# A change to a kernel

A Trainium2 kernel in raw Bass. Each change is traced through the code before it is run; then its result is given, and at the end why.

## The inputs

From the reference program:

~~~python
kernel_name = 'mk_gnn_resnorm_d2_gnn_r8_77a32c'
~~~

The reference program's inputs, by name, type and shape:

~~~text
x: float32 [6250, 128]
src: int32 [200000]
dst: int32 [200000]
edge_attr_128: float32 [200000, 128]
L0_gnn_msg_W1: float32 [384, 128]
L0_gnn_msg_b1: float32 [128]
L0_gnn_msg_W2: float32 [128, 128]
L0_gnn_msg_b2: float32 [128]
L0_gnn_upd_W1: float32 [256, 128]
L0_gnn_upd_b1: float32 [128]
L0_gnn_upd_W2: float32 [128, 128]
L0_gnn_upd_b2: float32 [128]
L0_gnn_ln_gamma: float32 [128]
L0_gnn_ln_beta: float32 [128]
L1_gnn_W1: float32 [256, 128]
L1_gnn_b1: float32 [128]
L1_gnn_W2: float32 [128, 128]
L1_gnn_b2: float32 [128]
~~~

## The kernel

This version passes the check below. Parts that the changes do not touch are left out, as marked.

~~~python
import numpy as np
import concourse.bass as bass
from concourse import mybir
from contextlib import ExitStack
F32, BF16, F16, I32 = mybir.dt.float32, mybir.dt.bfloat16, mybir.dt.float16, mybir.dt.int32
ALU = mybir.AluOpType
ACT = mybir.ActivationFunctionType
AX = mybir.AxisListType
N_NODES, N_EDGES, D = 6250, 200000, 128
P = 128
QT, GQ = 4, 7
GT = QT * GQ
GE = GT * P
GROUPS = -(-N_EDGES // GE)
TILES = GROUPS * GT
QUADS = GROUPS * GQ
EP = TILES * P
NB = -(-N_NODES // P)
NP_ = NB * P
NW = NP_ + P
# ... lines 21 to 25 left out
ROFF = [A2 * sum(w for _, w in WIN[:j]) for j in range(QT)]
RCOLS = ROFF[-1] + A2 * WIN[-1][1]
GW = 120
WN = 40
LR, LC = 3, 44
KR = 5
NLO = [max(0, 16 * q - 10) for q in range(GQ)]
KQ = 3 * WN
CQ, RE = 2, 3
CE = CQ * QT * P
UB, LAST_B = 4, 46
SLACK = 40
U_LEN = 9
VB, RA, RT, LEAD, AHEAD = 14, 4, 12, 4, 10
NQ = -(-(-(-N_EDGES // P)) // QT)
FULL = -(-N_EDGES // P)
LASTQ = P - W0
CLEARED = 96
CH = 7
CHUNKS = NB // CH
PARTS = [(0, 13), (13, 25), (25, 37), (37, NB)]
CN = CH * P
HN = CN // 2
SW = D + 1
SWP = 132
EPS = 1e-5
SKIP = 8192
def plan_units():
    units, lo = [], 0
    while lo < LAST_B:
        hi = min(lo + UB, LAST_B)
        units.append((lo, hi, -(-(P * hi + SLACK) // 112) * GQ + 1))
        lo = hi
    return units + [(LAST_B, NB, QUADS)]
def plan_visits(units):
# ... lines 61 to 77 stand in the diff
VISITS = plan_visits(UNITS)
LAST_UNITS = [(lo, min(lo + UB, NB)) for lo in range(0, NB, UB)]
def plan_last():
    at = []
    for lo, hi in LAST_UNITS:
        s = max(s for s, d, b0, b1 in VISITS if 112 * d - SLACK < P * hi) + 2
        at.append(max(s, at[-1] + 1 if at else 0))
    return at
LAST_AT = plan_last()
# ... lines 87 to 93 stand in the diff
    for i, (s, d, lo, hi) in enumerate(VISITS):
        r = i % RA
        if s >= QUADS + LEAD:
            r, late = late % RT, late + 1
        slots.append(r)
        before.append(used[r][-1] if r in used else None)
        used.setdefault(r, []).append(i)
        rounds.append(len(used[r]))
    return slots, before, rounds
SLOT, BEFORE, ROUND = plan_slots()
# ... lines 104 to 110 stand in the diff
def changes_of_sums():
    n, at = 0, {}
    for s in range(ENDQ):
# ... lines 114 to 122 stand in the diff
    return at
CHANGE = changes_of_sums()
def bass_gnn_two_layers(nc, x_nm, xT, eT, src_pt, dst_pt, src_row, dst_row, dst_first, dst_last,
                        mW1, mb1, mW2, mb2, uW1, ub1, uW2, ub2, gamma, beta, W1, b1, W2, b2, out,
                        force_general=False):
    def dram(name, shape, dt):
        return nc.dram_tensor(name, shape, dt).ap()
    P_d = dram("P_d", (NP_, D), F32)
    Q_d = dram("Q_d", (NW, 3 * D), BF16)
    rel_d = dram("rel_d", (EP,), BF16)
    A_d = dram("A_d", (GROUPS, P, NB * P), BF16)
    acc_d = dram("acc_d", (NW, SWP), F32)
    x1_d = dram("x1_d", (NP_, D), F32)
    x1T_d = dram("x1T_d", (P, NP_), F32)
    deg_d = dram("deg_d", (NP_,), F32)
    rdeg_d = dram("rdeg_d", (NP_,), F32)
    with ExitStack() as top:
        def sem(name, ctx=top):
            return ctx.enter_context(nc.semaphore(name))
        def sb(name, shape, dt=F32, ctx=top):
            return ctx.enter_context(nc.sbuf_tensor(name, shape, dt))
        sumT = sb("sumT", [P, NW])
        deg = sb("deg", [P, NW])
        flag = sb("flag", [1, 1], I32)
        offs = sb("offs", [1, QUADS], I32)
        gbase = sb("gbase", [1, GROUPS], I32)
        ident = sb("ident", [P, P])
        identb = sb("identb", [P, P], BF16)
        zrow = sb("zrow", [1, 2 * P], BF16)
        onesb = sb("onesb", [P, P], BF16)
        pid_i, pid, pidq = sb("pid_i", [P, 1], I32), sb("pid", [P, 1]), sb("pidq", [P, GQ])
        iota = sb("iota", [P, P], F16)
        iotaL = sb("iotaL", [P, LR, LC + 2], F16)
        iotaN = sb("iotaN", [P, GQ, KR, WN // KR + 2], F16)
        iotaK = [sb(f"iotaK{j}", [P, KR, A2 * w // KR + 2], F16) for j, (w0, w) in enumerate(WIN)]
# ... lines 158 to 181 left out
def run_parts(nc, builders, prefixes, sem, v):
    parts = []
    for build, prefix in zip(builders, prefixes):
        with ExitStack() as ctx:
            parts.append(build(nc, ctx, sem, lambda n, s, d=F32: ctx.enter_context(nc.sbuf_tensor(prefix + n, s, d)), v))
            v = {**v, **parts[-1]}
    with nc.Block() as block:
        @block.sync
        def _(sp):
            for part in parts:
                part["sync"](sp)
        @block.tensor
        def _(pe):
            for part in parts:
                part["tensor"](pe)
        @block.scalar
        def _(act):
            for part in parts:
                part["scalar"](act)
        @block.gpsimd
        def _(pool):
            for part in parts:
                part["gpsimd"](pool)
        @block.vector
        def _(dve):
            for part in parts:
                part["vector"](dve)
    return parts[-1]
def build_prepare(nc, ctx, sem, sb, v):
# ... lines 211 to 221 left out
    RP, RC = 2 * GROUPS, GE // 2
    R_i, RB_i, relR = sb("R_i", [RP, RC + 1], I32), sb("RB_i", [RP, 1], I32), sb("relR", [RP, RC], BF16)
    falls = sb("falls", [RP, RC], BF16)
    F_i, L_i = sb("F_i", [GROUPS, GT + 1], I32), sb("L_i", [GROUPS, GT], I32)
    F1_i = sb("F1_i", [1, TILES], I32)
    dF, dL = sb("dF", [GROUPS, GT]), sb("dL", [GROUPS, GT])
    bad = sb("bad", [GROUPS, 6, GT])
# ... lines 229 to 231 left out
    orow = sb("orow", [1, QUADS])
# ... lines 233 to 236 left out
    ps_p, ps_q = ([ctx.enter_context(nc.psum_tensor(f"ps_{n}{i}", [P, 8, D], F32)) for i in range(2)] for n in "pq")
# ... lines 238 to 247 left out
    def sync(sp):
# ... lines 249 to 254 left out
        for k in range(2):
            sp.dma_start(R_i[k * GROUPS:(k + 1) * GROUPS, :],
                         bass.AP(rows.tensor, rows.offset + k * RC, [[GE, GROUPS], [1, RC + 1]])).then_inc(r_in, 16)
# ... lines 258 to 266 left out
        for c in range(CHUNKS):
# ... lines 268 to 275 left out
            if c == 3:
                sp.wait_ge(rel_ready, 1)
                for k in range(2):
                    sp.dma_start(rel_d.rearrange("(g k c) -> k g c", k=2, c=RC)[k], relR[k * GROUPS:(k + 1) * GROUPS, :]).then_inc(st_r, 16)
# ... lines 280 to 283 left out
    def gpsimd(pool):
        pool.iota(pid_i[:], [[0, 1]], base=0, channel_multiplier=1).then_inc(made, 1)
        pool.iota(iota[:], [[1, P]], base=0, channel_multiplier=0, allow_small_or_imprecise_dtypes=True).then_inc(made, 1)
# ... lines 287 to 292 left out
        pool.iota(first_i[:], [[0, 1]], base=0, channel_multiplier=GE * N_NODES // N_EDGES).then_inc(made, 1)
# ... lines 294 to 296 left out
        pool.iota(iotaL[:, :, 0:LC], [[LC, LR], [1, LC]], base=0, **wide)
        for q in range(GQ):
            pool.iota(iotaN[:, q, :, 0:WN // KR], [[WN // KR, KR], [1, WN // KR]], base=NLO[q], **wide)
        for t, (w0, w) in zip(iotaK, WIN):
            n = A2 * w // KR
            pool.iota(t[:, :, 0:n], [[n, KR], [1, n]], base=w0, **wide).then_inc(made, 1)
        pool.wait_ge(made, 10)
        for m in (ident, identb):
            pool.affine_select(out=m[:], in_=m[:], compare_op=ALU.not_equal, fill=1.0, base=0,
                               pattern=[[-1, P]], channel_multiplier=1).then_inc(made, 1)
        pool.wait_ge(s_in, 16)
        for c in range(GT):
            q, t = divmod(c, QT)
            pool.indirect_dma_start(v["gath"][:, q, t * D:(t + 1) * D], None, v["x_nm"],
                                    bass.IndirectOffsetOnAxis(ap=v["src_i"][0][:, c:c + 1], axis=0)).then_inc(v["g_in"][q], 16)
    def tensor(pe):
        pe.wait_ge(w_in, 16)
        def table(c, half):
            ps, done, free = ((ps_p, p_mm, p_out), (ps_q, q_mm, qf_out))[half]
# ... lines 316 to 321 left out
            last.then_inc(done, 1)
# ... lines 323 to 340 left out
    def scalar(act):
        act.dma_start(v["src_i"][0][:], v["src_pt"][:, 0:GT]).then_inc(s_in, 16)
        firsts, lasts = v["dst_first"], v["dst_last"]
        with nc.allow_non_contiguous_dma(reason="one word for each group"):
            for k in range(2):
                act.dma_start(RB_i[k * GROUPS:(k + 1) * GROUPS, :],
                              firsts[0:TILES].rearrange("(g t) -> g t", t=GT)[:, 0:1]).then_inc(r_in, 16)
        act.dma_start(F_i[:], bass.AP(firsts.tensor, firsts.offset, [[GT, GROUPS], [1, GT + 1]])).then_inc(t_in, 16)
# ... lines 349 to 380 left out
    def vector(dve):
# ... lines 382 to 386 left out
        V = nc.vector
# ... lines 388 to 390 left out
        def checks():
# ... lines 392 to 398 left out
            Fq = q3(F)[:, :, 0:1].broadcast_to([GROUPS, GQ, QT])
            V.tensor_tensor(q3(dF[:]), q3(F), Fq, ALU.subtract)
            link(V.tensor_tensor(q3(dL[:]), q3(L_i[:]), Fq, ALU.subtract))
            for j, (w0, w) in enumerate(WIN):
# ... lines 403 to 407 left out
            V.tensor_tensor(dF[:, 0:GQ], off, F_i[:, 0:1].broadcast_to([GROUPS, GQ]), ALU.subtract)
            dve.wait_ge(made, 6)
            V.tensor_tensor(dF[:, GQ:GQ + 1], F_i[:, 0:1], first_i[0:GROUPS, :], ALU.subtract)
# ... lines 411 to 413 left out
            V.tensor_tensor(dL[:, 2 * GQ:3 * GQ], q3(L_i[:])[:, :, QT - 1], F_i[:, 0:1].broadcast_to([GROUPS, GQ]),
# ... lines 415 to 421 left out
            V.tensor_scalar(bad[:, 4, 0:1], dL[:, GQ:GQ + 1], float(GW - 1), None, ALU.is_gt)
            V.tensor_scalar(bad[:, 4, 3:4], dF[:, GQ:GQ + 1], float(SLACK), None, ALU.is_gt)
            V.tensor_scalar(bad[:, 4, 4:5], dF[:, GQ:GQ + 1], float(-SLACK), None, ALU.is_lt)
            V.tensor_scalar(bad[:, 4, 1:2], dF[:, GQ - 1:GQ], float(LASTQ), None, ALU.is_gt)
            link(V.tensor_scalar(bad[:, 4, 2:3], dF[:, GQ - 1:GQ], float(CLEARED - W0), None, ALU.is_lt))
            V.reduce_sum(bad1[0:GROUPS, 1:2], bad[:].rearrange("p a t -> p (a t)"), AX.X).then_inc(bad_ready, 1)
            F1 = F1_i[:].rearrange("p (g q t) -> p g q t", q=GQ, t=QT)[:, :, :, 0]
            link(V.tensor_tensor(orow[:].rearrange("p (g q) -> p g q", q=GQ), F1,
                                 F1[:, :, 0:1].broadcast_to([1, GROUPS, GQ]), ALU.subtract))
# ... lines 431 to 438 left out
        V.memset(v["sumT"][:], 0.0)
# ... lines 440 to 481 left out
def build_edges(nc, ctx, sem, sb, v):
# ... lines 483 to 485 left out
    sumT, deg, eps_col, ones_row = v["sumT"], v["deg"], v["eps_col"], v["ones_row"]
# ... lines 487 to 492 left out
    ps_l1 = [ctx.enter_context(nc.psum_tensor(f"ps_l1{k}", [P, 512], F32)) for k in range(2)]
    ps_u = ctx.enter_context(nc.psum_tensor("ps_u", [P, 512], F32))
    l1_mm = sem("l1_mm")
    u_xT_in, u_hidden, u_silu, u_out, u_scaled, u_skip, u_sum, u_sd, u_rs, u_x1, u_hi, u_lo, u_tr, u_xT = (
        sem(f"un_{n}") for n in ("xT_in", "hidden", "silu", "out", "scaled", "skip", "sum", "sd", "rs", "x1", "hi", "lo",
                                 "tr", "xT"))
    u_dv, x1_out, x1T_out = sem("un_parts"), sem("x1_out"), sem("x1T_out")
    either = iter((l1_mm, u_xT_in, u_hidden, u_silu, u_out, u_scaled, u_skip, u_sum, u_sd, u_rs, u_x1, u_hi, u_lo, u_tr, u_xT,
# ... lines 501 to 504 left out
    x1h = sb("x1h", [P, NB, 2, D], F16)
# ... lines 506 to 518 left out
    A_v = [sb(f"A_v{r}", [P, VB * P], BF16) for r in range(RA)]
# ... lines 520 to 527 left out
    low = [sb(f"low{k}", [P, GT]) for k in range(2)]
    edgeN = [sb(f"edgeN{k}", [P, QT, WN]) for k in range(2)]
    farN = sb("farN", [P, QT, WN])
    edgeB = [sb(f"edgeB{k}", [P, QT, WN], BF16) for k in range(2)]
    edgeL = [sb(f"edgeL{k}", [P, QT, LR * LC], BF16) for k in range(2)]
    edgeK = [sb(f"edgeK{k}", [P, RCOLS], BF16) for k in range(2)]
    pre = [sb(f"pre{k}", [P, QT * D]) for k in range(2)]
    h = [sb(f"h{k}", [P, QT, D]) for k in range(2)]
    counts = [sb(f"counts{k}", [P, A2, P], BF16) for k in range(2)]
    carry = [sb(f"carry{k}", [P, A2], BF16) for k in range(2)]
    A_v += [edgeK[k][:, 0:VB * P] for k in range(2)]
    A_v += [counts[k][:].rearrange("p a d -> p (a d)")[:, j * VB * P:(j + 1) * VB * P] for k in range(2) for j in range(3)]
    xT_l, x_l = [gath[:, i, :] for i in range(3)], [gath[:, 3 + i, :] for i in range(3)]
    hT_l, z_l = pre, [t[:, 0:UB * D] for t in eT_c]
    ps_h, ps_y = ps_pre, [ps_cnt[:, k, :] for k in range(2)]
    w1, w2, b1_sb, b2bc = v["w1"], v["w2"], v["b1_sb"], v["b2bc"]
    zrow, onesb = v["zrow"], v["onesb"]
    e_in, i_in, r_in = v["e_in"], v["i_in"], v["r_in"]
    s_in = [sem(f"s_in{k}") for k in range(2)]
    q_in = [sem(f"q_in{k}") for k in range(2)]
    c_out = [sem(f"c_out{k}") for k in range(2)]
    prepared = sem("prepared")
    turn_mm, turned = sem("turn_mm"), sem("turned")
    nodes = sem("nodes")
    onehots = sem("onehots")
    keyed, far, near = sem("keyed"), sem("far"), sem("near")
    pre_mm, cnt_mm, sum_mm = sem("pre_mm"), sem("cnt_mm"), sem("sum_mm")
    pre_add, silu, cnt_copy = sem("pre_add"), sem("silu"), sem("cnt_copy")
    carried = sem("carried")
    changed = sem("sums_changed")
    dv = sem("key_parts")
    a_in = [sem(f"av_in{r}") for r in range(RT)]
    l_xT_in, l_x_in, l_out = ([sem(f"l_{n}{i}") for i in range(3)] for n in ("xT_in", "x_in", "out"))
# ... lines 561 to 566 stand in the diff
    def columns(u):
        lo, hi, s0 = UNITS[u]
        return slice(lo * P, hi * P), hi - lo
    def last_at(s, k):
        return LAST_AT.index(s - k) if s - k in LAST_AT else None
    def last_columns(w):
        lo, hi = LAST_UNITS[w]
        return slice(lo * P, hi * P), hi - lo
    def sync(sp):
        v["settled"](sp)
        def load_q(g):
            base = sp.value_load(gbase[0:1, g:g + 1], min_val=0, max_val=NP_ - 1)
            first = v["Q_d"][bass.ds(base, WN), :]
            rest = v["Q_d"][bass.ds(base + NLO[1], WN), :]
            sp.dma_start(Qw[g % 2][:, 0, :], bass.AP(first.tensor, first.offset, [[D, KQ], [1, D]])).then_inc(q_in[g % 2], 16)
            sp.dma_start(Qw[g % 2][:, 1:GQ, :], bass.AP(rest.tensor, rest.offset, [[D, KQ], [3 * D * (NLO[2] - NLO[1]), GQ - 1],
                                                                                [1, D]])).then_inc(q_in[g % 2], 16)
        def load_ids(g):
            k = g % 2
            sp.dma_start(src_i[k][:], v["src_pt"][:, g * GT:(g + 1) * GT]).then_inc(s_in[k], 16)
            sp.dma_start(dst_i[k][:], v["dst_pt"][:, g * GT:(g + 1) * GT]).then_inc(i_in[k], 16)
            sp.dma_start(first_i[k][:], v["dst_first"][g * GT:(g + 1) * GT].partition_broadcast(P)).then_inc(i_in[k], 16)
            load_q(g)
        def load_chunk_of(s):
            c = s // CQ + RE
            if s % CQ == CQ - 1 and c < QUADS // CQ and s < NQ:
                sp.wait_ge(nodes, s + 1)
                sp.dma_start(rel_c[c % RE][:], v["rel_d"][c * CE:(c + 1) * CE].partition_broadcast(KQ)).then_inc(r_in[c % RE], 16)
                sp.wait_ge(pre_mm, s + 1)
                sp.dma_start(eT_c[c % RE][:], v["eT"][:, c * CE:(c + 1) * CE]).then_inc(e_in[c % RE], 16)
        def store(g, part):
            lo, hi = PARTS[part]
            sp.wait_ge(cnt_copy, min(g * GQ + GQ, NQ))
            sp.dma_start(v["A_d"][g][:, lo * P:hi * P],
                         counts[g % 2][:, lo:hi, :].rearrange("p a d -> p (a d)")).then_inc(c_out[g % 2], 16)
        def load_visit(i):
            s, d, lo, hi = VISITS[i]
            r = SLOT[i]
            if BEFORE[i] is not None:
                sp.wait_ge(l1_mm, BEFORE[i] + 1)
            if r >= RA:
                sp.wait_ge(cnt_mm, NQ)
            if r >= RA + 2:
                sp.wait_ge(c_out[(r - RA - 2) // 3], 16 * len(PARTS) * (GROUPS // 2))
            sp.wait_ge(c_out[d % 2], 16 * len(PARTS) * (d // 2 + 1))
            sp.dma_start(A_v[r][:, 0:(hi - lo) * P], v["A_d"][d][:, lo * P:hi * P]).then_inc(a_in[r], 16)
        def unit_loads(s):
            u = unit_at(s, -4)
            if u is not None:
# ... lines 616 to 620 left out
            if u is not None:
# ... lines 622 to 625 left out
            if u is not None:
# ... lines 627 to 629 left out
        def unit_degrees(s):
            u = unit_at(s, 2)
            if u is not None:
                cols, n = columns(u)
                sp.wait_ge(changed, CHANGE["sums", UNITS[u][2] // GQ - 1])
                sp.dma_start(v["deg_d"][cols].rearrange("(a n) -> a n", a=1), deg[0:1, cols]).then_inc(dg_io, 16)
            u = unit_at(s, 4)
            if u is not None:
# ... lines 638 to 641 left out
            if u is not None:
# ... lines 643 to 646 left out
            if u is not None:
# ... lines 648 to 651 left out
        def fast():
# ... lines 653 to 655 left out
            for s in range(ENDQ):
                g, q = divmod(s, GQ)
                load_chunk_of(s)
                if q == 1 and 1 <= g < GROUPS - 1:
                    sp.wait_ge(sum_mm, g * GQ)
                    load_ids(g + 1)
                if 1 <= q <= len(PARTS) and 1 <= g <= GROUPS:
# ... lines 663 to 665 left out
                for i in LOADS_AT.get(s, ()):
# ... lines 667 to 669 left out
            for k in range(2):
                sp.wait_ge(c_out[k], 16 * len(PARTS) * (GROUPS // 2))
# ... lines 672 to 681 left out
    def gpsimd(pool):
        v["settled"](pool)
        v["table_stored"](pool)
        def fast():
            for g in range(1, GROUPS):
                pool.wait_ge(s_in[g % 2], 16 * ((g + 1) // 2))
                for q in range(GQ):
                    pool.wait_ge(pre_add, (g - 1) * GQ + q + 1)
                    for t in range(QT):
                        c = q * QT + t
                        if g * GT + c >= FULL:
                            continue
                        pool.indirect_dma_start(
                            gath[:, q, t * D:(t + 1) * D], None, v["P_d"],
                            bass.IndirectOffsetOnAxis(ap=src_i[g % 2][:, c:c + 1], axis=0)).then_inc(g_in[q], 16)
            for w in range(len(LAST_UNITS)):
                cols, n = last_columns(w)
                pool.wait_ge(changed, CHANGE["visit", LAST_VISIT[w]])
                pool.wait_ge(dg_io, 64 * (1 + next(u for u, (b0, b1, s0) in enumerate(UNITS) if LAST_UNITS[w][1] <= b1)))
                nc.gpsimd.tensor_tensor(sumT[:, cols], sumT[:, cols], deg[:, cols], ALU.mult).then_inc(l_mean, 1)
        fork(pool, flag, fast, gen["gpsimd"], force_general)
    def vector(dve):
        v["settled"](dve)
        V = nc.vector
        def make_keys(g):
# ... lines 707 to 721 left out
            for j, (w0, w) in enumerate(WIN):
# ... lines 723 to 729 left out
            c, o = s // CQ, (s % CQ) * QT * P
            if s % CQ == 0:
                dve.wait_ge(r_in[c % RE], 16 * (c // RE + 1))
            if s >= 2:
                dve.wait_ge(pre_mm, s - 1)
            V.tensor_scalar(nodeE[s % 2][:], rel_c[c % RE][:, o:o + QT * P], pidq[0:KQ, s % GQ:s % GQ + 1], None, ALU.is_equal).then_inc(nodes, 1)
        def hots(s):
            x, k, q = s % 2, (s // GQ) % 2, s % GQ
            if s >= 2:
                dve.wait_ge(cnt_mm, s - 1)
            for j in range(QT):
                V.tensor_scalar(edgeL[x][:, j, :], iotaL[:, :, 0:LC], low[k][:, q * QT + j:q * QT + j + 1], None, ALU.is_equal)
            for j, (w0, w) in enumerate(WIN):
                last = V.tensor_scalar(edgeK[x][:, ROFF[j]:ROFF[j] + A2 * w], iotaK[j][:, :, 0:A2 * w // KR],
                                       key[k][:, q * QT + j:q * QT + j + 1], None, ALU.is_equal)
            last.then_inc(onehots, 1)
        def add(s):
            g, q = divmod(s, GQ)
            dve.wait_ge(pre_mm, s + 1)
            if s >= 2:
                dve.wait_ge(silu, s - 1)
            if s < GQ:
                V.tensor_copy(pre[s % 2][:], ps_pre[s % 2][:]).then_inc(pre_add, 1)
                return
            dve.wait_ge(g_in[q], 16 * (QT * g + min(QT, FULL - s * QT)))
            V.tensor_tensor(pre[s % 2][:], ps_pre[s % 2][:], gath[:, q, :], ALU.add).then_inc(pre_add, 1)
        def add_sums(g):
            base = dve.value_load(gbase[0:1, g:g + 1], min_val=0, max_val=NP_ - 1)
            dve.wait_ge(sum_mm, min((g + 1) * GQ, NQ))
            if g >= 1:
                dve.wait_ge(changed, CHANGE["sums", g] - 1)
            V.tensor_tensor(sumT[:, bass.ds(base, P)], ps_sum[:, 0:P], sumT[:, bass.ds(base, P)], ALU.add)
            V.tensor_tensor(deg[0:1, bass.ds(base, P)], ps_sum[0:1, P:2 * P], deg[0:1, bass.ds(base, P)],
                            ALU.add).then_inc(changed, 1)
        def add_visit(i):
# ... lines 765 to 771 stand in the diff
            parts[0] += 1
            ins.then_inc(u_dv, 1)
            dve.wait_ge(u_dv, parts[0])
        def unit_step(s):
            u = unit_at(s, 1)
            if u is not None:
                cols, n = columns(u)
                dve.wait_ge(u_hidden, u + 1)
                dve.wait_ge(changed, CHANGE["zero", u] - 1)
                V.memset(sumT[:, cols], 0.0).then_inc(changed, 1)
            u = unit_at(s, 2)
            if u is not None:
                cols, n = columns(u)
                dve.wait_ge(u_out, u + 1)
                for j in range(n):
                    last = V.bn_stats(st_u[:, j, :], ps_u[:, j * D:(j + 1) * D])
                link(last)
                if u > 0:
                    dve.wait_ge(u_sd, 2 * u)
                    dve.wait_ge(u_x1, u)
                for j in range(n):
                    last = V.bn_aggr(mv_u[0][:, j, :], st_u[:, j, :])
                link(last)
                for j in range(n):
                    last = V.scalar_tensor_tensor(z_u[:, j, :], ps_u[:, j * D:(j + 1) * D], mv_u[0][:, j, 0:1], gbc[:],
                                                  ALU.subtract, ALU.mult)
                last.then_inc(u_scaled, 1)
            u = unit_at(s, 4)
            if u is not None:
                cols, n = columns(u)
                dve.wait_ge(u_sd, 2 * u + 1)
                link(V.reciprocal(rs_u[0][:, 0:n], sd_u[0][:, 0:n]))
                dve.wait_ge(u_skip, u + 1)
# ... lines 805 to 815 left out
            if u is not None:
# ... lines 817 to 822 left out
            if u is not None:
                lo, hi, s0 = UNITS[u]
                dve.wait_ge(u_hi, u + 1)
                V.tensor_tensor(x1h[:, lo:hi, 1, :], x_u[:, 0:hi - lo, :], x1h[:, lo:hi, 0, :], ALU.subtract).then_inc(u_lo, 1)
            u = unit_at(s, 6)
            if u is not None:
# ... lines 829 to 837 left out
        def last_step(s):
            w = last_at(s, 3)
            if w is not None:
# ... lines 841 to 850 left out
                                       ALU.add).then_inc(l_z, 1)
                dve.wait_ge(l_z, 2 * w + 2)
                for j in range(n):
                    last = V.bn_stats(st_l[:, j, :], z[:, j, :])
                l_link(last)
                if w >= 2:
                    dve.wait_ge(l_norm, w - 1)
                for j in range(n):
                    last = V.bn_aggr(mv_l[k][:, j, :], st_l[:, j, :])
                last.then_inc(l_var, 1)
            w = last_at(s, 5)
            if w is not None:
                n, k = last_columns(w)[1], w % 2
                dve.wait_ge(l_sd, w + 1)
                l_link(V.reciprocal(rs_l[k][:, 0:n], sd_l[k][:, 0:n]))
                V.scalar_tensor_tensor(shift_l[k][:, 0:n], mv_l[k][:, 0:n, 0], -1.0, rs_l[k][:, 0:n], ALU.mult,
                                       ALU.mult).then_inc(l_rs, 1)
        def fast():
            make_keys(0)
            clear(0)
            expand(0)
            expand(1)
            dve.wait_ge(prepared, 1)
            hots(0)
            for s in range(ENDQ):
                g, q = divmod(s, GQ)
                if s < NQ:
                    add(s)
                if q == 0 and 0 < g <= GROUPS:
                    add_sums(g - 1)
                if s + 2 < NQ:
                    expand(s + 2)
                if s + 1 < NQ:
# ... lines 884 to 891 stand in the diff
                if g + 1 < GROUPS and q == 5:
                    clear(g + 1)
                last_step(s)
        fork(dve, flag, fast, gen["vector"], force_general)
    def tensor(pe):
        v["settled"](pe)
        v["banks_read"](pe)
        T = nc.tensor
        def turn(s):
            pe.wait_ge(g_in[s], 16 * QT)
            if s >= 2:
                pe.wait_ge(turned, s - 1)
            for t in range(QT):
                last = T.matmul(ps_l1[s % 2][:, t * P:(t + 1) * P], gath[:, s, t * D:(t + 1) * D], ident[:], is_transpose=True,
                                start=True, stop=True)
            last.then_inc(turn_mm, 1)
        def products(s):
            g, q = divmod(s, GQ)
            c, x = s // CQ, s % 2
            if s % CQ == 0:
                pe.wait_ge(e_in[c % RE], 16 * (c // RE + 1))
            if q == 0:
                pe.wait_ge(q_in[g % 2], 32 * (g // 2 + 1))
            pe.wait_ge(nodes, s + 1)
            if s < GQ:
                pe.wait_ge(turned, s + 1)
            if s >= 2:
                pe.wait_ge(pre_add, s - 1)
            for t in range(QT):
                e0 = ((s % CQ) * QT + t) * P
                o = ps_pre[x][:, t * D:(t + 1) * D]
                T.matmul(o, eT_c[c % RE][:, e0:e0 + P], wc[:], start=True, stop=False)
                if s < GQ:
# ... lines 925 to 927 left out
        def count(s):
            g, q = divmod(s, GQ)
            x = s % 2
            pe.wait_ge(onehots, s + 1)
            if s >= 1:
                pe.wait_ge(cnt_copy, s)
            for b in range(2):
                o = ps_cnt[:, b, 0:AB * W0].rearrange("p (a d) -> p a d", d=W0)
                for j, (w0, w) in enumerate(WIN):
                    r = edgeK[x][:, ROFF[j] + b * AB * w:ROFF[j] + (b + 1) * AB * w].rearrange("p (a d) -> p a d", d=w)
                    last = T.matmul(o[:, :, w0:w0 + w], edgeL[x][:, j, 0:P], r, start=(j == 0),
                                    stop=(j == QT - 1 and q == 0), skip_group_check=True)
            if q > 0:
                pe.wait_ge(carried, g * (GQ - 1) + q)
                for b in range(2):
                    o = ps_cnt[:, b, 0:AB * W0].rearrange("p (a d) -> p a d", d=W0)
                    last = T.matmul(o[:, :, 0:1], identb[:], carry[x][:, b * AB:(b + 1) * AB].unsqueeze(2),
                                    start=False, stop=True, skip_group_check=True)
            last.then_inc(cnt_mm, 1)
        def sums(s):
            g, q = divmod(s, GQ)
            x = s % 2
            pe.wait_ge(silu, s + 1)
            if q == 0:
                if g > 0:
                    pe.wait_ge(changed, CHANGE["sums", g - 1])
                T.matmul(ps_sum[:, 0:2 * P], zrow[:, 0:P], zrow[:], start=True, stop=True)
            cols = slice(NLO[q], NLO[q] + WN)
            for t in range(QT):
                T.matmul(ps_sum[:, cols], h[x][:, t, :], edgeN[x][:, t, :], start=False, stop=True, skip_group_check=True)
            for t in range(QT):
                last = T.matmul(ps_sum[:, P + NLO[q]:P + NLO[q] + WN], onesb[:], edgeB[x][:, t, :], start=False, stop=True,
                                skip_group_check=True)
            last.then_inc(sum_mm, 1)
        def visit(i):
            s, d, lo, hi = VISITS[i]
# ... lines 964 to 974 stand in the diff
            u = unit_at(s, 0)
            if u is not None:
                cols, n = columns(u)
                o = ps_u[:, 0:n * P]
                pe.wait_ge(changed, CHANGE["sums", s // GQ - 1])
                pe.wait_ge(u_xT_in, 16 * (u + 1))
                if u > 0:
                    pe.wait_ge(u_xT, u)
                T.matmul(o, wagg[:], sumT[:, cols], start=True, stop=False)
                T.matmul(o, bagg[:], deg[0:1, cols], start=False, stop=False)
                T.matmul(o, u1a[:], xT_u[:, 0:n * P], start=False, stop=True).then_inc(u_hidden, 1)
            u = unit_at(s, 1)
            if u is not None:
                cols, n = columns(u)
                pe.wait_ge(u_silu, u + 1)
                T.matmul(ps_u[:, 0:n * D], ones_row[:], ub2bc[0:1, :].unsqueeze(1).broadcast_to([1, n, D]), start=True, stop=True)
                for j in range(n):
                    o = ps_u[:, j * D:(j + 1) * D]
                    T.matmul(o, hT_u[:, j * P:(j + 1) * P], u2[:], start=False, stop=True, skip_group_check=True)
                    last = T.matmul(o, xT_u[:, j * P:(j + 1) * P], ident[:], start=False, stop=True, skip_group_check=True)
                last.then_inc(u_out, 1)
            u = unit_at(s, 3)
            if u is not None:
                cols, n = columns(u)
                pe.wait_ge(u_scaled, u + 1)
                T.matmul(ps_u[:, 0:n * D], ones_row[:], bbc[0:1, :].unsqueeze(1).broadcast_to([1, n, D]), start=True, stop=True)
                for j in range(n):
                    last = T.matmul(ps_u[:, j * D:(j + 1) * D], xT_u[:, j * P:(j + 1) * P], ident[:], start=False, stop=True,
                                    skip_group_check=True)
                last.then_inc(u_skip, 1)
            u = unit_at(s, 8)
            if u is not None:
                cols, n = columns(u)
# ... lines 1008 to 1012 left out
        def last_step(s):
            w = last_at(s, 0)
            if w is not None:
                cols, n = last_columns(w)
                k = w % 2
                o = ps_h[k][:, 0:n * P]
                if w == 0:
                    pe.wait_ge(v["l1_in"], 64)
                    pe.wait_ge(pre_add, NQ)
                    pe.wait_ge(cnt_copy, NQ)
                if w >= 2:
                    pe.wait_ge(l_relu, w - 1)
                pe.wait_ge(l_xT_in[w % 3], 16 * (w // 3 + 1))
                T.matmul(o, w1[:, 0, :], xT_l[w % 3][:, 0:n * P], start=True, stop=False)
                pe.wait_ge(l_mean, w + 1)
                T.matmul(o, w1[:, 1, :], sumT[:, cols], start=False, stop=True).then_inc(l_hidden, 1)
            w = last_at(s, 2)
            if w is not None:
                n, k = last_columns(w)[1], w % 2
                pe.wait_ge(l_relu, w + 1)
                if w >= 2:
                    pe.wait_ge(l_z, 2 * (w - 2) + 1)
                for j in range(n):
                    last = T.matmul(ps_y[k][:, j * D:(j + 1) * D], hT_l[k][:, j * P:(j + 1) * P], w2[:], start=True, stop=True)
                last.then_inc(l_y, 1)
        def fast():
            turn(0)
            turn(1)
            products(0)
            count(0)
            for s in range(ENDQ):
                if s + 1 < NQ:
                    products(s + 1)
# ... lines 1046 to 1053 stand in the diff
                if s + 1 < NQ:
                    count(s + 1)
        fork(pe, flag, fast, gen["tensor"], force_general)
    def scalar(act):
        v["settled"](act)
        A = nc.scalar
        def copy_counts(s, off, off_next):
            g, q = divmod(s, GQ)
            k, x = g % 2, s % 2
            if q == 0:
                act.wait_ge(prepared, g + 1)
            act.wait_ge(cnt_mm, s + 1)
            A.activation(counts[k][:].rearrange("p (b a) d -> p b a d", b=2)[:, :, :, bass.ds(off, W0)],
                         ps_cnt[:, :, 0:AB * W0].rearrange("p b (a d) -> p b a d", d=W0),
                         ACT.Copy).then_inc(cnt_copy, 1)
            if q < GQ - 1 and s + 1 < NQ:
                act.wait_ge(cnt_copy, s + 1)
                A.activation(carry[1 - x][:].unsqueeze(2), counts[k][:, :, bass.ds(off_next, 1)],
                             ACT.Copy).then_inc(carried, 1)
        def turn(s):
            act.wait_ge(turn_mm, s + 1)
            A.activation(gath[:, s, :], ps_l1[s % 2][:], ACT.Copy).then_inc(turned, 1)
        def distances(s):
            k, q = (s // GQ) % 2, s % GQ
            act.wait_ge(keyed, s // GQ + 1)
            if s >= 1:
                act.wait_ge(near, s)
            for j in range(QT):
                last = A.activation(farN[:, j, :], iotaN[:, q, :, 0:WN // KR], ACT.Square, scale=-1.0,
                                    bias=rel_g[k][:, q * QT + j:q * QT + j + 1])
            last.then_inc(far, 1)
        def equals(s):
            x = s % 2
# ... lines 1087 to 1089 left out
            A.activation(edgeN[x][:], farN[:], ACT.Relu, scale=-1.0, bias=1.0)
            A.activation(edgeB[x][:], farN[:], ACT.Relu, scale=-1.0, bias=1.0).then_inc(near, 1)
        def activate(s):
# ... lines 1093 to 1098 left out
            A.activation(h[x][:, :, 0:D], pre[x][:].rearrange("p (t n) -> p t n", n=D), ACT.Silu).then_inc(silu, 1)
            if s + 1 < NQ:
                equals(s + 1)
        def unit_step(s):
            u = unit_at(s, 0)
            if u is not None:
# ... lines 1105 to 1108 left out
                A.activation(hT_u[:, 0:n * P], ps_u[:, 0:n * P], ACT.Silu, bias=ub1[:, 0:1]).then_inc(u_silu, 1)
            for k, at in ((0, 3), (1, 5)):
                u = unit_at(s, at)
                if u is not None:
                    n = columns(u)[1]
                    act.wait_ge((u_scaled, u_sum)[k], u + 1)
                    A.activation(sd_u[k][:, 0:n], mv_u[k][:, 0:n, 1], ACT.Sqrt, bias=eps_col[:, 0:1]).then_inc(u_sd, 1)
            u = unit_at(s, 7)
            if u is not None:
                lo, hi, s0 = UNITS[u]
# ... lines 1119 to 1123 left out
                for j in range(hi - lo):
                    last = A.activation(x_u[:, j, :], z_u[:, j, :], ACT.Identity, scale=rs_u[1][:, j:j + 1], bias=shift_u[:, j:j + 1])
                last.then_inc(u_x1, 1)
                act.wait_ge(u_x1, u + 1)
                A.activation(x1h[:, lo:hi, 0, :], x_u[:, 0:hi - lo, :], ACT.Copy).then_inc(u_hi, 1)
            u = unit_at(s, 8)
            if u is not None:
# ... lines 1131 to 1134 left out
                A.activation(xT1_u[:, 0:n * P], ps_u[:, 0:n * P], ACT.Copy).then_inc(u_xT, 1)
# ... lines 1136 to 1148 left out
        def last_step(s):
            w = last_at(s, 1)
            if w is not None:
# ... lines 1152 to 1157 left out
                A.activation(hT_l[k][:, 0:n * P], ps_h[k][:, 0:n * P], ACT.Relu, bias=b1_sb[:, 0:1]).then_inc(l_relu, 1)
            w = last_at(s, 4)
            if w is not None:
# ... lines 1161 to 1164 left out
                A.activation(sd_l[k][:, 0:n], mv_l[k][:, 0:n, 1], ACT.Sqrt, bias=eps_col[:, 0:1]).then_inc(l_sd, 1)
            w = last_at(s, 6)
            if w is not None:
# ... lines 1168 to 1170 left out
                for j in range(n):
                    last = A.activation(z[:, j, :], z[:, j, :], ACT.Identity, scale=rs_l[k][:, j:j + 1], bias=shift_l[k][:, j:j + 1])
# ... lines 1173 to 1200 left out
    fast_only = [turn_mm, turned, *s_in, *q_in, *c_out, prepared, nodes, onehots, keyed, far, near, pre_mm, cnt_mm, sum_mm, pre_add, silu, cnt_copy, carried,
                 changed, dv, *a_in, *l_xT_in, *l_x_in, *l_out, l_mean, l_hidden, l_relu, l_y, l_z, l_var, l_sd, l_rs, l_norm,
                 l_dv, dg_io, dg_ready]
    return dict(sync=sync, tensor=tensor, scalar=scalar, gpsimd=gpsimd, vector=vector, fast_only=fast_only)
def fork(eng, flag, fast, general, force_general):
    bad = eng.value_load(flag[0:1, 0:1], min_val=0, max_val=1)
    if force_general is None:
# ... lines 1208 to 1213 left out
def general_path(nc, ctx, sem, sb, v, layer, e_buf, ps_a, ps_b):
    ident, wc, acc_d = v["ident"], v["wc"], v["acc_d"]
    L = f"{layer}"
# ... lines 1217 to 1219 left out
    before = sb("g_before" + L, [P, P])
# ... lines 1221 to 1234 left out
    turn, done = sem("g_turn" + L), sem("g_done" + L)
    DVE_STEPS = 7
    def sync(sp):
# ... lines 1238 to 1243 left out
        with sp.Fori(0, TILES) as t:
            sp.wait_ge(done, t + 1)
            if layer == 0:
                sp.dma_start(e_buf[:, 0:P], v["eT"][:, bass.ds(t * P, P)]).then_inc(ld["e"], 16)
            with nc.allow_non_contiguous_dma(reason="one index for each partition"):
                sp.dma_start(src_c[:], v["src_row"][bass.ds(t * P, P)].rearrange("(p a) -> p a", a=1)).then_inc(ld["src"], 16)
                sp.dma_start(dst_c[:], v["dst_row"][bass.ds(t * P, P)].rearrange("(p a) -> p a", a=1)).then_inc(ld["dst"], 16)
            sp.dma_start(dst_r[:], v["dst_row"][bass.ds(t * P, P)].partition_broadcast(P)).then_inc(ld["dsts"], 16)
        sp.wait_ge(done, TILES + 1)
        with sp.Fori(0, NB) as b:
            sp.wait_ge(bc, b + 1)
            sp.dma_start(back[:], acc_d[bass.ds(b * P, P), :]).then_inc(bk, 16)
    def gpsimd(pool):
# ... lines 1257 to 1260 left out
        pool.affine_select(out=before[:], in_=before[:], compare_op=ALU.is_ge, fill=1.0, base=0,
                           pattern=[[1, P]], channel_multiplier=-1).then_inc(mk, 1)
        table = v["P_d"] if layer == 0 else v["x1_d"]
        at = lambda c: bass.IndirectOffsetOnAxis(ap=c, axis=0)
        pool.wait_ge(zr, 16 * (NW // P + layer))
        pool.sem_inc(done, 1)
        with pool.Fori(0, TILES) as t:
# ... lines 1268 to 1270 left out
            if layer == 0:
                pool.indirect_dma_start(rows[:], None, table, at(src_c[:, 0:1])).then_inc(ga["rows"], 16)
                pool.indirect_dma_start(q_rows[:], None, v["Q_d"], at(dst_c[:, 0:1])).then_inc(ga["q"], 16)
            else:
                pool.indirect_dma_start(hm[:, 0:D], None, table, at(src_c[:, 0:1])).then_inc(ga["rows"], 16)
            pool.indirect_dma_start(old[:], None, acc_d, at(dst_c[:, 0:1])).then_inc(ga["old"], 16)
            pool.wait_ge(vm, DVE_STEPS * (t + 1))
            pool.sem_inc(turn, 1)
            pool.indirect_dma_start(acc_d, at(row_to[:, 0:1]), new[:], None,
                                    bounds_check=NW - 1, oob_is_err=False).then_inc(sc, 16)
            pool.wait_ge(sc, 16 * (t + 1))
            pool.sem_inc(done, 1)
    def vector(dve):
        V = nc.vector
        dve.wait_ge(mk, 2)
        with dve.Fori(0, TILES) as t:
# ... lines 1287 to 1293 left out
            dve.wait_ge(done, t + 1)
# ... lines 1295 to 1301 left out
            if layer == 0:
# ... lines 1303 to 1306 left out
                for part in range(3):
                    dve.wait_ge(sm, 4 * t + part + 1)
                    V.tensor_tensor(tmp[:], tmp[:], q_rows[:, part * D:(part + 1) * D], ALU.add).then_inc(sm, 1)
# ... lines 1310 to 1313 left out
    def scalar(act):
# ... lines 1315 to 1319 left out
        with act.Fori(0, NB) as b:
            act.wait_ge(pm, (2 - layer) * TILES + b + 1)
            last = nc.scalar.activation(v["sumT"][:, bass.ds(b * P, P)], ps_a[:, 0:P], ACT.Copy)
            if layer == 0:
                last = nc.scalar.activation(v["deg"][0:1, bass.ds(b * P, P)], ps_a[0:1, P:2 * P], ACT.Copy)
            last.then_inc(bc, 1)
    def tensor(pe):
        T = nc.tensor
# ... lines 1328 to 1336 left out
        with pe.Fori(0, NB) as b:
# ... lines 1338 to 1342 left out
def build_nodes(nc, ctx, sem, sb, v):
    x1 = sb("x1", [P, NB, D])
# ... lines 1345 to 1347 left out
    for build, prefix in ((update_0, "u0_"), (sums_1, ""), (update_1, "")):
        with ExitStack() as part:
            parts.append(build(nc, part, sem, lambda n, s, d=F32: part.enter_context(nc.sbuf_tensor(prefix + n, s, d)), v))
            v = {**v, **parts[-1]}
    def program(name, eng):
        def general(eng):
            for part in parts:
                part[name](eng)
        fork(eng, v["flag"], lambda: eng.nop(), general, v["force_general"])
    with nc.Block() as block:
        @block.sync
        def _(sp):
            program("sync", sp)
        @block.tensor
        def _(pe):
            program("tensor", pe)
        @block.scalar
        def _(act):
            program("scalar", act)
        @block.gpsimd
        def _(pool):
            program("gpsimd", pool)
        @block.vector
        def _(dve):
# ... lines 1372 to 1384 left out
        last = V.bn_stats(st[:, j % CH, :], z[:, j, :])
    link(last)
    for j in range(c * CH, (c + 1) * CH):
        last = V.bn_aggr(mv[:, j, :], st[:, j % CH, :])
# ... lines 1389 to 1394 left out
def update_0(nc, ctx, sem, sb, v):
    sumT, deg, ident = v["sumT"], v["deg"], v["ident"]
    x1, x1T = v["x1"], v["x1T"]
    u1a, wagg, bagg, u2, ub1, ub2bc, gbc, bbc = (v[n] for n in ("u1a", "wagg", "bagg", "u2", "ub1_sb", "ub2bc", "gbc", "bbc"))
    R, RB = 3, 4
# ... lines 1400 to 1405 left out
    mv = [sb(f"mv{i}", [P, NB, 2]) for i in range(2)]
    sd = [sb(f"sd{i}", [P, NB]) for i in range(2)]
    rs = [sb(f"rs{i}", [P, NB]) for i in range(2)]
    shift = sb("shift", [P, NB])
    eps_col = v["eps_col"]
    dg = sb("dg", [P, NB])
# ... lines 1412 to 1421 left out
    def sync(sp):
        for c in range(CHUNKS):
# ... lines 1424 to 1430 left out
            if c == 2:
                sp.dma_start(v["deg_d"].rearrange("(a n) -> a n", a=1), deg[0:1, 0:NP_]).then_inc(dg_io, 16)
                sp.wait_ge(dg_io, 16)
                sp.dma_start(dg[:], v["deg_d"].rearrange("(p j) -> p j", j=NB)).then_inc(dg_io, 16)
                load_weights(nc, sp, v)
        sp.wait_ge(dg_ready, 1)
        sp.dma_start(v["rdeg_d"].rearrange("(p j) -> p j", j=NB), dg[:]).then_inc(dg_io, 16)
        sp.wait_ge(dg_io, 48)
    def transpose(pe, c):
        T = nc.tensor
# ... lines 1441 to 1447 left out
    def tensor(pe):
        T = nc.tensor
        def hidden(c):
# ... lines 1451 to 1453 left out
            for i in range(2):
                T.matmul(ps_h[c % 2][:, i, 0:HN], wagg[:], sumT[:, cols[i]], start=True, stop=False)
# ... lines 1456 to 1478 left out
    def scalar(act):
        A = nc.scalar
        for i in range(CHUNKS + 4):
            if i < CHUNKS:
# ... lines 1483 to 1485 left out
                A.activation(hT_c[i % 2][:], ps_h[i % 2][:, :, 0:HN], ACT.Silu, bias=ub1[:, 0:1]).then_inc(h_act, 1)
# ... lines 1487 to 1492 left out
            if 1 <= i <= CHUNKS:
                c = i - 1
                act.wait_ge(stat1, c + 1)
                for j in range(c * CH, (c + 1) * CH):
                    last = A.activation(z[:, j, :], z[:, j, :], ACT.Identity, scale=rs[0][:, j:j + 1], bias=shift[:, j:j + 1])
                last.then_inc(norm1, 1)
            if i >= 4:
                c = i - 4
                act.wait_ge(t_mm, c + 1)
                A.activation(x1T[:, c * CN:c * CN + 4 * P], ps_t[:, 0, :], ACT.Copy)
                A.activation(x1T[:, c * CN + 4 * P:(c + 1) * CN], ps_t[:, 1, 0:3 * P], ACT.Copy).then_inc(t_cp, 1)
# ... lines 1504 to 1519 left out
        V = nc.vector
# ... lines 1521 to 1559 left out
def sums_1(nc, ctx, sem, sb, v):
    ps = [ctx.enter_context(nc.psum_tensor(f"ps_n{i}", [P, 512], F32)) for i in range(2)]
    gen = general_path(nc, ctx, sem, sb, v, 1, None, ps[0], ps[1])
    def settled(eng):
        for done in (v["x_norm"], v["t_cp"]):
            eng.wait_ge(done, CHUNKS)
# ... lines 1566 to 1582 left out
    def gpsimd(pool):
        settled(pool)
        gen["gpsimd"](pool)
        pool.wait_ge(gen["bc"], NB + 1)
    return dict(sync=sync, tensor=tensor, scalar=scalar, gpsimd=gpsimd, vector=vector)
def update_1(nc, ctx, sem, sb, v):
    sumT, rdeg = v["sumT"], v["deg"]
# ... lines 1590 to 1592 left out
    z = sb("l1_z", [P, NB, D])
    st = sb("l1_st", [P, CH, 6])
    mv = sb("l1_mv", [P, NB, 2])
    sd, rs, shift = sb("l1_sd", [P, NB]), sb("l1_rs", [P, NB]), sb("l1_shift", [P, NB])
# ... lines 1597 to 1605 left out
    def gpsimd(pool):
        pool.wait_ge(v["rdeg_in"], 16)
        for c in range(CHUNKS):
            cols = slice(c * CN, (c + 1) * CN)
            nc.gpsimd.tensor_tensor(sumT[:, cols], sumT[:, cols], rdeg[:, cols], ALU.mult).then_inc(scaled, 1)
    def tensor(pe):
        T = nc.tensor
        pe.wait_ge(v["l1_in"], 64)
        def hidden(c, half):
# ... lines 1615 to 1618 left out
            for i in range(2):
                cols = slice(c * CN + i * HN, c * CN + (i + 1) * HN)
                last = T.matmul(ps_h[c % 2][:, i, 0:HN], w1[:, half, :], (x1T, sumT)[half][:, cols],
# ... lines 1622 to 1658 left out
        V = nc.vector
# ... lines 1660 to 1714 left out
~~~

## The check

Each version is built for the chip and then run in the instruction-level simulator with its race detector on. The run must end, and the outputs must be finite and agree with the reference within bounds. A version can fail by a data race, a semaphore race, a deadlock, NaN or inf, wrong values, a read of memory that it has not written, or a refusal by the build. The simulator fills memory that was never written with NaN and refuses most reads of bytes that still belong to an earlier tile.

## Change 1, to the kernel above

~~~diff
--- before.py
+++ after.py
@@ -61,17 +61,20 @@
     done, visits, s = [0] * GROUPS, [], 0
     while sum(done) < GROUPS * NB:
         ready = max([hi for lo, hi, s0 in units if s0 + U_LEN <= s], default=0)
-        best = None
-        for d in range(GROUPS):
-            if s < (d + 1) * GQ + GQ + 2 or ready < NB and 112 * d + SLACK + GW > P * ready:
-                continue
-            n = min(ready - done[d], VB)
-            if n > 0 and (n >= 8 or s >= QUADS - 2 * GQ) and (best is None or n > best[0] and ready < NB):
-                best = (n, d)
-        if best:
-            n, d = best
-            visits.append((s, d, done[d], done[d] + n))
-            done[d] += n
+        left = VB
+        for _ in range(2 if s < QUADS else 1):
+            best = None
+            for d in range(GROUPS):
+                if s < (d + 1) * GQ + GQ + 2 or ready < NB and 112 * d + SLACK + GW > P * ready:
+                    continue
+                n = min(ready - done[d], left)
+                if n >= (4 if s < QUADS - 2 * GQ else 1) and (best is None or n > best[0] and ready < NB):
+                    best = (n, d)
+            if best:
+                n, d = best
+                visits.append((s, d, done[d], done[d] + n))
+                done[d] += n
+                left -= n
         s += 1
     return visits
 UNITS = plan_units()
@@ -87,7 +90,7 @@
 L_LEN = 8
 ENDQ = LAST_AT[-1] + L_LEN + 1
 UNIT_AT = {s0 + k: (u, k) for u, (lo, hi, s0) in enumerate(UNITS) for k in range(-4, U_LEN + 1)}
-VISIT_AT = {s: i for i, (s, d, lo, hi) in enumerate(VISITS)}
+VISITS_AT = {s: [i for i, v in enumerate(VISITS) if v[0] == s] for s, d, lo, hi in VISITS}
 LAST_VISIT = [max(i for i, (s, d, b0, b1) in enumerate(VISITS) if 112 * d - SLACK < P * hi) for lo, hi in LAST_UNITS]
 def plan_slots():
     slots, used, before, rounds, late = [], {}, [], [], 0
@@ -104,7 +107,8 @@
 def plan_loads():
     at, last = {}, 0
     for i, (s, d, lo, hi) in enumerate(VISITS):
-        last = max(last, s - (AHEAD if s >= QUADS + AHEAD + LEAD else LEAD))
+        last = max(last, s - (AHEAD if s >= QUADS + AHEAD + LEAD else LEAD),
+                   -1 if BEFORE[i] is None else VISITS[BEFORE[i]][0])
         at.setdefault(last, []).append(i)
     return at
 LOADS_AT = plan_loads()
@@ -114,9 +118,9 @@
         if s % GQ == 0 and 0 < s <= QUADS:
             n += 1
             at["sums", s // GQ - 1] = n
-        if s - 1 in VISIT_AT:
+        for i in VISITS_AT.get(s - 1, ()):
             n += 1
-            at["visit", VISIT_AT[s - 1]] = n
+            at["visit", i] = n
         if UNIT_AT.get(s, (0, 0))[1] == 1:
             n += 1
             at["zero", UNIT_AT[s][0]] = n
@@ -561,6 +565,8 @@
     l_mean, l_hidden, l_relu, l_y, l_z, l_var, l_sd, l_rs, l_norm, l_dv = (
         sem(f"l_{n}") for n in ("mean", "hidden", "relu", "y", "z", "var", "sd", "rs", "norm", "parts"))
     dg_io, dg_ready = sem("dg_io"), sem("dg_ready")
+    def l1_part(i):
+        return ps_l1[i % 2][:, i // 2 % 4 * P:i // 2 % 4 * P + GW]
     def unit_at(s, k):
         u, j = UNIT_AT.get(s, (None, None))
         return u if j == k else None
@@ -765,7 +771,7 @@
             base = dve.value_load(gbase[0:1, VISITS[i][1]:VISITS[i][1] + 1], min_val=0, max_val=NP_ - 1)
             dve.wait_ge(l1_mm, i + 1)
             dve.wait_ge(changed, CHANGE["visit", i] - 1)
-            V.tensor_tensor(sumT[:, bass.ds(base, GW)], ps_l1[i % 2][:, 0:GW], sumT[:, bass.ds(base, GW)],
+            V.tensor_tensor(sumT[:, bass.ds(base, GW)], l1_part(i), sumT[:, bass.ds(base, GW)],
                             ALU.add).then_inc(changed, 1)
         parts = [0]
         def link(ins):
@@ -884,8 +890,8 @@
                     if q == GQ - 1:
                         dve.wait_ge(prepared, g + 2)
                     hots(s + 1)
-                if s - 1 in VISIT_AT:
-                    add_visit(VISIT_AT[s - 1])
+                for i in VISITS_AT.get(s - 1, ()):
+                    add_visit(i)
                 unit_step(s)
                 if g + 1 < GROUPS and q == 2:
                     make_keys(g + 1)
@@ -964,11 +970,11 @@
             A = A_v[SLOT[i]]
             pe.wait_ge(a_in[SLOT[i]], 16 * ROUND[i])
             pe.wait_ge(u_lo, 1 + next(u for u, (b0, b1, s0) in enumerate(UNITS) if hi <= b1))
-            if i >= 2:
-                pe.wait_ge(changed, CHANGE["visit", i - 2])
+            if i >= 8:
+                pe.wait_ge(changed, CHANGE["visit", i - 8])
             for a in range(lo, hi):
                 for part in range(2):
-                    last = T.matmul(ps_l1[i % 2][:, 0:GW], x1h[:, a, part, :], A[:, (a - lo) * P:(a - lo) * P + GW],
+                    last = T.matmul(l1_part(i), x1h[:, a, part, :], A[:, (a - lo) * P:(a - lo) * P + GW],
                                     start=(a == lo and part == 0), stop=(a == hi - 1 and part == 1))
             last.then_inc(l1_mm, 1)
         def unit_step(s):
@@ -1046,8 +1052,8 @@
                 if s + 2 < GQ:
                     turn(s + 2)
                 unit_step(s)
-                if s in VISIT_AT:
-                    visit(VISIT_AT[s])
+                for i in VISITS_AT.get(s, ()):
+                    visit(i)
                 last_step(s)
                 if s < NQ:
                     sums(s)
~~~

### Trace

1. The diff, hunk by hunk.
 - `plan_visits`: up to two visits per step before QUADS, sharing `left = VB` (14) blocks, with a minimum of 4 blocks, or 1 late.
 - `VISITS_AT`: step to list of visits, replacing a single index.
 - `plan_loads`: a load is issued no earlier than the step of `BEFORE[i]`.
 - `changes_of_sums`: counts every visit of step s-1.
 - `l1_part(i)`: `ps_l1[i % 2]`, columns from `i // 2 % 4 * 128`, width 120.
 - `add_visit`: VectorE reads `l1_part(i)`.
 - VectorE loop: adds all visits of step s-1.
 - `visit`: TensorE writes `l1_part(i)`; the wait on `changed` goes from visit i-2 to i-8.
 - TensorE loop: issues all visits of step s.

2. Do two visits in one step overrun a slot? The first takes n at most 14, the second at most 14-n. A slot of `A_v` has VB*P columns, so each visit fits. `done[d] += n` happens before the second search, so blocks cannot be taken twice. Once the first visit uses all 14, `left` is 0 and no n passes the minimum. The planner closes.

3. Can `plan_loads` hang SP? Take visit i in slot i%4 before QUADS+LEAD. `BEFORE[i]` is i-4, and SP waits `l1_mm >= i-3`. At two visits per step, visits i-4 and i-3 can share step s-2, so a load at s-4 would make SP wait for work two steps ahead of its own loop. The new max moves that load to step s-2. TensorE reaches visit i-4 there with inputs loaded earlier: `eT` chunk c is issued at step 3c-7 and needed at `products(3c)` in step 3c-1, while ids for g+1 go at q=1 and are needed about five steps later. Stores of group d end by step (d+1)*7+4, before a load at (d+1)*7+5 or later. No cycle appears in the printed lines. `last` never decreases, so load order remains visit order.

4. Does `CHANGE` agree with VectorE's order? VectorE in step s runs `add_sums(g-1)` when q=0, then the adds of step s-1 in list order, then `unit_step`, whose zeroing is at k=1. The counter goes sums, visits, zero. Each add waits for `CHANGE["visit", i] - 1` and adds 1, all from one engine, so two adds at overlapping `sumT` columns are ordered. That holds, and no second engine increments `changed`.

5. Slot semaphores: `a_in[r]` receives 16 per load, and the next load into r waits for the previous visit's `l1_mm`, which itself followed `a_in`. `ROUND[i]` counts the loads of that slot. One load in flight per semaphore, so no value can be met by a different load.

6. Are the new PSUM columns in bounds? Largest offset is 3*128 = 384, plus 120 gives 504 of 512. Visits 0 to 7 map as: 0 bank A column 0, 1 bank B column 0, 2 A 128, 3 B 128, 4 A 256, 5 B 256, 6 A 384, 7 B 384. Visit 8 returns to A 0 and waits for visit 0's add. Bytes are therefore not overwritten before being read.

7. Does `start` break a neighbour's accumulation? The Trainium skill's PSUM page says that the first matmul's flag clears written bits over the whole 2 KiB bank and not the data. On TensorE, visit 2 begins after visit 0's last matmul, because matmuls complete in program order. Visit 0's group is finished, so clearing its bits alters no sum. Values survive this point.

8. Is there an order between TensorE writing bank A for visit i+2 and VectorE reading bank A for visit i? Formerly `if i >= 2: pe.wait_ge(changed, CHANGE["visit", i - 2])` gave it: visit 2 waited for add 0. Now only visit 8 waits for add 0. The reading side is `dve.wait_ge(l1_mm, i + 1)`: add 0 can begin as soon as visit 0 ends, with nothing about visits 2, 4 or 6.

9. Could the step loop's other waits close this? Take visits 0 and 1 at step t-1 and visits 2 and 3 at step t. Before visit 2 TensorE passes `products(t+1)`: `nodes >= t+2` and `pre_add >= t`. The first comes from `expand(t+1)`, in VectorE step t-1; the second from `add(t-1)`, the same step. `count(t)` at the end of TensorE step t-1 needs `onehots >= t+1`, from `hots(t)`, again VectorE step t-1. Add 0 stands in VectorE step t, after `add(t)`, `expand(t+2)` and `hots(t+1)`. None of those waits covers it. `sums(t-1)` needs `silu >= t`, from ScalarE, which depends on `add(t-1)`: also earlier.

10. Does the opposite direction close it? VectorE's step t starts with `add(t)`, waiting for `pre_mm >= t+1`, that is `products(t)` in TensorE step t-1. `hots(t+1)` waits for `cnt_mm >= t`, `count(t-1)`, earlier still. VectorE is not made to wait until visit 2 ends. Reads of add 0 and writes of visit 2 are concurrent in the same bank and partitions, in different columns. One visit of 14 blocks is 28 matmuls, so the write stretch is long.

11. The tail, after QUADS: one visit per step, and `products`, `count` and `sums` are guarded by NQ. TensorE then waits in `visit` for `a_in`, `u_lo` and add i-8. With twelve load slots there, visit i+2 can follow i+1 directly while add i reads the bank. `last_step` adds waits only at the steps in `LAST_AT`, after the relevant adds, so it does not separate adjacent visits in general. The `unit_step` wait on `CHANGE["sums", ...]` fires at unit starts only.

12. Do disjoint columns excuse it? The skill's PSUM page says that two engines on the same bank and 32-partition quadrant collide even at disjoint columns, and that software must guard by bank. Both accesses span all 128 partitions, so all quadrants coincide. The other double-buffered banks with printed waits keep such a guard, for example `ps_pre` through `pre_add` and `ps_cnt` through `cnt_copy`; the changed wait is the one that protected `ps_l1`.

13. Weighing: planner, loads, counters and slots close, and the sums would be numerically right by bytes. The removed i-2 wait leaves a TensorE write and a VectorE read of one bank unordered for nearly every pair i, i+2. The forecast is a PSUM bank conflict reported as a data race; the remaining doubt is whether the detector judges by bank or by bytes.

Verdict before the run: it fails with a data race (chance of passing: 24 in 100).

### Result

The version failed with a data race.

~~~text
PsumBankConflict: PSUM bank conflict (core 0): PE WRITE(ps_l10) and the earlier DVE READ(ps_l10) both use PSUM bank 5, partitions 0-31, and nothing orders them: the earlier instruction is DVE instruction #682 and engine PE is only synchronized with DVE instructions through #671.
Prior Instruction I-42308 : DVE TensorTensor out=[dt.float32@sumT_set:R[DVE_tmp_42311][[6400, 128], [1, 120]]] in=[dt.float32@ps_l10_set:[[512, 128], [1, 120]], dt.float32@sumT_set:R[DVE_tmp_42311][[6400, 128], [1, 120]]] op=AluOpType.add  update:S[sums_changed]++1
Current Instruction I-6053 :  PE Matmult wait:S[un_lo]>=1 out=[dt.float32@ps_l10_set+128:[[512, 128], [1, 120]]] in=[dt.bfloat16@A_v2_set:[[1792, 128], [1, 120]], dt.float16@x1h_set:[[12544, 128], [1, 128]]] start_tensor_calc=True stop_tensor_calc=False tile_size=(128, 128) tile_position=(0, 0) 
~~~

## Trying a fix

Step 8 found this. PE `I-6053` writes `ps_l10` at +128 from `A_v2`: visit 2, with no `changed` wait because 2 is below 8. DVE `I-42308`, #682, adds visit 0; PE knows #671. The bank guard must return to `i - 2`.

~~~diff
--- before.py
+++ after.py
@@ -971,6 +971,6 @@
             pe.wait_ge(a_in[SLOT[i]], 16 * ROUND[i])
             pe.wait_ge(u_lo, 1 + next(u for u, (b0, b1, s0) in enumerate(UNITS) if hi <= b1))
-            if i >= 8:
-                pe.wait_ge(changed, CHANGE["visit", i - 8])
+            if i >= 2:
+                pe.wait_ge(changed, CHANGE["visit", i - 2])
             for a in range(lo, hi):
                 for part in range(2):
~~~

Every visit now waits for the previous add from its bank. Deadlock is the new risk, but a step holds at most two visits, of opposite parity, so visit `i - 2` stands in an earlier step. Its add in VectorE step t asks TensorE only for work through step t-1. The two-visit plan, loads and column parts stay. Left-out lines and a hidden load or counter fault keep some doubt. Chance of passing: 85 in 100.

The patched version passed the check.

The run confirms that waiting for the add of visit `i - 2` closes the bank conflict without a deadlock; it was not run on a chip. The patch cures the fault and keeps two visits in a step. It gives up the run-ahead of up to eight visits, so the four column parts of `l1_part` now gain no extra overlap. The forecast's "Every visit now waits" is false for visits 0 and 1, which have no earlier add.

## Why change 1 failed

The deciding rule, from the message and the Trainium skill's PSUM page, is that two engines may not use one bank and quadrant at once, even at disjoint columns. Before the change, `if i >= 2` protected these lines. The page says that an overlap raises an error and that colliding reads mostly return wrong data, so a run on a chip would go wrong when the two overlap in time (not run).

The trace in hindsight. Steps 8 to 10 decided it, with step 12 supplying the bank rule.

Step 3 is false: "`eT` chunk c is issued at step 3c-7 and needed at `products(3c)` in step 3c-1". With `CQ, RE = 2, 3` and `c = s // CQ + RE`, the issue is at step 2c-5 and the need at `products(2c)` in step 2c-1.

Step 12 is false in "other double-buffered banks", as to `ps_cnt`: `count(s)` uses both halves every step and, from s = 1, waits for `cnt_copy` >= s, so it is single-buffered.

Step 3's "needed about five steps later" fits the `Qw` windows only: VectorE calls `make_keys(g + 1)` at `q == 2`, one step after `load_ids(g + 1)` at `q == 1` (the body of `make_keys` is left out).

Step 11 is false in "only at the steps in `LAST_AT`": TensorE's `last_step` also waits, on `l_relu` and `l_z`, two steps later through `last_at(s, 2)`. None of these slips touches the forecast.

Step 3's store timing rested on left-out lines. Step 13's doubt, whether the detector judges by bank or by bytes, is settled: it judges by bank and partitions.

To carry over. When several accumulators are packed into one PSUM bank and a wait is loosened to match the reuse of columns, check that each engine's accesses to that bank are still ordered against every other engine's accesses to it in the same 32-partition quadrant, reads and writes alike and at any column.
